# A change to a kernel

A Trainium2 kernel in raw Bass. Each change is traced through the code before it is run; then its result is given, and at the end why.

## The inputs

From the reference program:

~~~python
kernel_name = 'mk_perceiver_d1_seqx_r8_d2a0ea'
~~~

The reference program's inputs, by name, type and shape:

~~~text
x: float32 [128, 32, 128]
ctx_768: float32 [128, 257, 96]
L0_xattn_Wq: float32 [128, 1024]
L0_xattn_Wk: float32 [96, 1024]
L0_xattn_Wv: float32 [96, 1024]
L0_xattn_Wo: float32 [1024, 128]
L0_xattn_bo: float32 [128]
L0_attn_mix_k: float32 [1, 1, 128]
L0_attn_mix_v: float32 [1, 1, 128]
L0_attn_mix_r: float32 [1, 1, 128]
L0_attn_W_key: float32 [128, 128]
L0_attn_W_value: float32 [128, 128]
L0_attn_W_receptance: float32 [128, 128]
L0_attn_W_output: float32 [128, 128]
L0_attn_time_decay: float32 [16]
L0_attn_time_first: float32 [16]
L0_ffn_Wr: float32 [8, 128]
L0_ffn_br: float32 [8]
L0_ffn_W1: float32 [8, 512, 128]
L0_ffn_b1: float32 [8, 512]
L0_ffn_W2: float32 [8, 128, 512]
L0_ffn_b2: float32 [8, 128]
~~~

## The kernel

This version passes the check below. Parts that the changes do not touch are left out, as marked.

~~~python
from contextlib import ExitStack
import concourse.bass as bass
from concourse import mybir
ALU = mybir.AluOpType
ACT = mybir.ActivationFunctionType
AX = mybir.AxisListType
F32 = mybir.dt.float32
F16 = mybir.dt.float16
I32 = mybir.dt.int32
U32 = mybir.dt.uint32
P = 128
EPS = 1e-5
FMAX = 3.4028234663852886e38
def wait(eng, sem, value):
    if isinstance(value, int) and value <= 0:
        return
    eng.wait_ge(sem, value)
class Chain:
    def __init__(self, eng, sem):
        self.eng, self.sem, self.base, self.count = eng, sem, 0, 0
    def at(self, base):
        self.base, self.count = base, 0
    def link(self, ins):
        self.count += 1
        ins.then_inc(self.sem, 1)
        self.eng.wait_ge(self.sem, self.base + self.count)
# ... lines 27 to 29 left out
def perceiver_layer_kernel(nc, x, ctx, Wq, Wk, Wv, Wo, bo, mix_k, mix_v, mix_r, W_key, W_value,
                           W_rec, W_out, decay, first, Wr, br, W1, b1, W2, b2, out):
    B, N, C = x.shape
    _, M, CC = ctx.shape
    HD = Wq.shape[1]
    H = 16
# ... lines 36 to 38 left out
    G = TOK // P
    GB = P // N
    QT = H * N // P
# ... lines 42 to 47 left out
    CT = G // CH
# ... lines 49 to 55 left out
    MG = 2
    MS = MG * GB
    MT = MG * P
# ... lines 59 to 71 left out
    with top:
        bank = [top.enter_context(nc.psum_tensor(f"bank{i}", [P, 512], F32)) for i in range(8)]
        R = sb("R", [P, G, RW])
        X = R[:, :, 0:C]
# ... lines 76 to 85 left out
        stats2 = sb("stats2", [P, MG, 6])
        mv = sb("mv", [P, MG, 2])
# ... lines 88 to 94 left out
        xd = sb("xd", [P, MG, C])
# ... lines 96 to 99 left out
        xm = sb("xm", [P, 2, MT])
        ek = sb("ek", [P, MT])
        er = sb("er", [P, MT])
        er1 = sb("er1", [P, MT])
        esum = sb("esum", [P, MT])
        ekv = sb("ekv", [P, MT])
        fab = sb("fab", [P, 2, MT])
        cs = sb("cs", [P, 2, MS, N + 1])
        sraw = sb("sraw", [P, 2, MT])
        scl = sb("scl", [P, 2, MT])
        sst = sb("sst", [P, 2, MT])
        num = sb("num", [P, MT])
        den = sb("den", [P, MT])
        denm = sb("denm", [P, MT])
        rec = sb("rec", [P, MT])
        oT = sb("oT", [P, MT])
        w2r = sb("w2r", [P, 4, C])
        w2T = sb("w2T", [P, 4, C])
# ... lines 118 to 122 left out
        nlw = sb("nlw", [P, 2])
# ... lines 124 to 126 left out
        iap = sb("iap", [P, N + 1])
        blk = sb("blk", [P, P])
        onesn = sb("onesn", [P, N])
# ... lines 130 to 157 left out
        s_ctxT = sem("s_ctxT")
        s_cT = sem("s_cT")
# ... lines 160 to 170 left out
        s_L12 = sem("s_L12")
# ... lines 172 to 176 left out
        s_Ol = sem("s_Ol")
        s_y = sem("s_y")
        s_res = sem("s_res")
# ... lines 180 to 185 left out
        s_m = {n: sem("m_" + n) for n in ("w", "zero", "stat", "mv", "rs", "rs2", "xd", "xn", "xT", "xc", "k", "v", "r", "ek", "er", "er1", "sum",
# ... lines 187 to 204 left out
        s_f = {n: sem("f_" + n) for n in ("xn", "xT", "xc", "lg", "rt")}
        s_xs = [sem(f"s_xs{u}") for u in range(4)]
        s_store = [sem(f"s_store{u}") for u in range(4)]
        s_t = {n: sem("t_" + n) for n in ("xn", "xT", "xh", "xl", "h", "hr", "hh", "hl", "y", "yb", "out")}
# ... lines 209 to 283 left out
        before = lsb("before", [P, G, E])
# ... lines 285 to 319 left out
        def pe_ctxT(n, s8, s4):
            wait(nc.tensor, s_clo, n + 1)
            wait(nc.tensor, s_cT, n)
            wait(nc.tensor, s_L12, n - 2)
# ... lines 324 to 328 left out
        def pe_scores(n, par, b, s4, tiles):
            wait(nc.tensor, s_cT, n + 1)
            wait(nc.tensor, s_lcol, n + 1)
            for t in tiles:
                wait(nc.tensor, s_exp, QT * n + 1 if t == 3 else QT * (n - 1) + (t or 3) + 1)
# ... lines 334 to 338 left out
        def pe_q(k, c, tok, b=3, free=None):
            wait(nc.tensor, s_ql, k if free is None else free)
            for hh in range(QT):
                h = QT * c + hh
# ... lines 343 to 346 left out
        def pe_pv(n, par, s8, gp, b, pairs):
            wait(nc.tensor, s_Ol, n)
            k = 0
            for w, p, s in ((chi, Th, s_Th), (clo, Th, None), (chi, Tl, s_Tl)):
                for c in range(MC):
                    if s is not None:
                        wait(nc.tensor, s, MC * n + c + 1)
                    nc.tensor.matmul(bank[6][0:CC, :], w[:, s8, c, :], p[:, par, c, :], start=(k == 0), stop=False)
                    k += 1
            wait(nc.tensor, s_L12, n + 1)
            if b == 0:
                wait(nc.tensor, s_z[gp], 16 * QT * pairs)
            for t in range(QT):
# ... lines 360 to 371 stand in the diff
            for t in range(QT):
                last = nc.tensor.transpose(bank[4 + c][:, t * P:(t + 1) * P], Pn[:, par, t, c * P:(c + 1) * P],
                                           identf[:, :])
            last.then_inc(s_T, 1)
        def exists(n, last=B):
# ... lines 377 to 384 stand in the diff
                if (j + 1) % GB == 0:
                    wait(nc.tensor, s_ql, n + 5)
                pe_scores(n + 1, ((j + 1) // GB) % NP2, (j + 1) % GB, (j + 1) % 4, (0, 1, 2))
# ... lines 388 to 393 stand in the diff
                pe_pv(n - 1, (j - 1) % NP2, (j - 1) % NC8, ((j - 1) // GB) % NP2, (j - 1) % GB,
                      it + 1 + (j - 1) // NC8)
            if exists(n + 2):
# ... lines 397 to 404 stand in the diff
                wait(nc.tensor, s_pn, n + 1)
                pe_probsT(n, n_par(j), 0)
            pe_mix(it, j, n)
            if exists(n):
                pe_probsT(n, n_par(j), 1)
        def chunk(it, back):
# ... lines 411 to 428 stand in the diff
            else:
# ... lines 430 to 472 stand in the diff
            n, g, jj, gp = where(it, j)
            if exists(n - 1):
                wait(nc.scalar, s_PV, n - 2)
                for c in range(MC):
                    wait(nc.scalar, s_T, MC * (n - 1) + c + 1)
# ... lines 478 to 480 left out
            for t in range(QT):
                if exists(n + 1):
                    if t == 0:
                        wait(nc.scalar, s_elo, n)
                    wait(nc.scalar, s_nmax, QT * (n + 1) + t + 1)
                    nc.scalar.activation(Pe[:, n_par(j + 1), t, :], bank[SB[t]][:, 0:M], ACT.Exp,
                                         bias=nmax[:, n_par(j + 1), t:t + 1],
                                         accum_out=sums[:, n_par(j + 1), t:t + 1]).then_inc(s_exp, 1)
                if t == 2 and exists(n + 5):
# ... lines 490 to 496 stand in the diff
            act_mix(it, j)
        def act_cT(n, s4):
            wait(nc.scalar, s_ctxT, n + 1)
# ... lines 500 to 513 stand in the diff
                wait(nc.scalar, s_m["xm"], 2 * c)
                wait(nc.scalar, s_m["dx"], c + 1)
# ... lines 516 to 528 stand in the diff
                nc.scalar.activation(er[:, :], bank[3][:, 0:MT], ACT.Exp, scale=-1.0).then_inc(s_m["er"], 1)
                wait(nc.scalar, s_m["dm"], c)
                wait(nc.scalar, s_m["er"], c + 1)
                nc.scalar.activation(er1[:, :], er[:, :], ACT.Copy, bias=1.0).then_inc(s_m["er1"], 1)
        def q_view(buf, par, c):
            return buf[:, par, :, c * P:(c + 1) * P].rearrange("p b (h t) -> p h b t", h=QT)
        def act_q(k, par, c, b=3):
            wait(nc.scalar, s_q, k + 1)
            wait(nc.scalar, s_S, QT * (k - c) - QT * GB)
            nc.scalar.activation(q_view(qh, par, c), bank[b][0:CC, :].rearrange("p (h b t) -> p h b t", h=QT, b=GB),
                                 ACT.Copy).then_inc(s_qh, 1)
        def dve_q(k, par, c, b=3):
            wait(nc.vector, s_qh, k + 1)
            nc.vector.tensor_tensor(q_view(ql, par, c), bank[b][0:CC, :].rearrange("p (h b t) -> p h b t", h=QT, b=GB),
# ... lines 543 to 649 stand in the diff
                .then_inc(s_cT, 1)
        def pool_prep(n, s8, par, b):
            wait(nc.gpsimd, s_PV, n - 7)
            nc.gpsimd.tensor_tensor(chi[:, s8, :, :], raw[:, par, b, :, :],
                                    one[:, 0:1].unsqueeze(2).broadcast_to([P, MC, CC]), ALU.mult)\
                .then_inc(s_chi, 1)
            wait(nc.gpsimd, s_chi, n + 1)
            nc.gpsimd.tensor_tensor(clo[:, s8, :, :], raw[:, par, b, :, :], chi[:, s8, :, :], ALU.subtract)\
                .then_inc(s_clo, 1)
        def pool_last(n, s4):
            wait(nc.gpsimd, s_S, QT * (n - 3))
            nc.gpsimd.tensor_copy(cT[:, s4, :, MC * P:M], c256T[:, :, bass.ds(n, 1)]).then_inc(s_lcol, 1)
        def pool_step(it, j):
            n, g, jj, gp = where(it, j)
            if exists(n + 1):
                wait(nc.gpsimd, s_rs, n + 2)
                wait(nc.gpsimd, s_T, MC * n)
                par = n_par(j + 1)
                nc.gpsimd.tensor_tensor(Pn[:, par, :, :], Pe[:, par, :, :],
                                        rsum[:, par, :].unsqueeze(2).broadcast_to([P, QT, M]), ALU.mult)\
# ... lines 670 to 672 left out
                lastcol = Pn[:, par, :, LAST:M].rearrange("p t o -> p (t o)")
                e12 = e12p[:, par, 0:LR].rearrange("p (r t) -> p r t", t=QT)
                nc.gpsimd.tensor_tensor(e12[:, 0:R3:2, :], lastcol.unsqueeze(1).broadcast_to([P, 2, QT]),
                                        one[:, 0:1].unsqueeze(2).broadcast_to([P, 2, QT]), ALU.mult).then_inc(s_ehi, 1)
                wait(nc.gpsimd, s_ehi, n + 2)
                nc.gpsimd.tensor_tensor(e12[:, 1, :], lastcol, e12[:, 0, :], ALU.subtract).then_inc(s_elo, 1)
            if exists(n + 4):
                if (j + 4) % GB == 0:
                    wait(nc.gpsimd, s_ctx[((j + 4) // GB) % NP2], 16 * (it + 1 + ((j + 4) // GB - ((j + 4) // GB) % NP2) // NP2))
                pool_prep(n + 4, (j + 4) % NC8, ((j + 4) // GB) % NP2, (j + 4) % GB)
# ... lines 683 to 697 stand in the diff
                wait(nc.gpsimd, s_m["rs"], r + 3)
                nc.gpsimd.tensor_tensor(rsq[:, :], rs0[:, :], rs0[:, :], ALU.mult).then_inc(s_m["rs"], 1)
                wait(nc.gpsimd, s_m["rs"], r + 4)
                nc.gpsimd.tensor_tensor(rsv[:, :], rsq[:, :], rsv[:, :], ALU.mult).then_inc(s_m["rs"], 1)
# ... lines 702 to 765 stand in the diff
        def over_seqs(a):
            return a.unsqueeze(1).broadcast_to([P, MS, N])
        def over_tiles(eng, step, routed=True):
            def block(it):
                pack = eng.value_load(pk[0:1, bass.ds(it, 1)], min_val=0, max_val=E ** NV - 1) if routed else None
# ... lines 771 to 774 left out
            with eng.Fori(3, NT // UN) as it:
# ... lines 776 to 779 left out
        def dve_stats(k):
            nc.vector.bn_stats(stats[:, bass.ds(k, 1), :].rearrange("p o s -> p (o s)"),
                               X[:, bass.ds(k, 1), :].rearrange("p o c -> p (o c)")).then_inc(s_ln, 1)
        def dve_var(chain, base):
            chain.at(base + G)
            nc.vector.wait_ge(chain.sem, base + G)
            chain.mark(nc.vector.tensor_tensor(tmpv[:, :], stats[:, :, 1], stats[:, :, 4], ALU.add))
            chain.mark(nc.vector.tensor_tensor(std[:, :], stats[:, :, 1], stats[:, :, 4], ALU.subtract))
            chain.link(nc.vector.tensor_tensor(rst[:, :], stats[:, :, 2], stats[:, :, 5], ALU.add))
# ... lines 789 to 791 left out
        def dve_rstd(chain, phase):
            nc.vector.tensor_tensor(varp[:, :], varp[:, :], tmpv[:, :], ALU.add).then_inc(s_var, 1)
# ... lines 794 to 815 left out
        def _(sp):
            GX = G // 4
            for i in range(4):
                sp.dma_start(X[:, GX * i:GX * (i + 1), :], xt_dram[:, GX * i:GX * (i + 1), :]).then_inc(s_x[i], 16)
            sp.dma_start(wq_r[:, :], Wq).then_inc(s_w, 16)
            sp.dma_start(wk_r[:, :], Wk).then_inc(s_w, 16)
            sp.dma_start(wv_r[:, :], Wv).then_inc(s_w, 16)
            sp.dma_start(wo_r[:, :, :], Wo.rearrange("(a p) c -> p a c", p=P)).then_inc(s_w, 16)
            sp.dma_start(bob[:, :], bo.rearrange("(o c) -> o c", o=1).broadcast_to([P, C])).then_inc(s_bo, 16)
            sp.dma_start(c256[:, :], ctx[:, LAST, :]).then_inc(s_c256, 16)
            def load_ctx(g, par):
                b0 = GB * g
                wait(sp, s_clo, GB * (g - 1))
                sp.dma_start(raw[:, par, :, 0:MC, :], ctx_main[:, bass.ds(b0, GB), :, :]).then_inc(s_ctx[par], 16)
            def load_z(g, par):
                wait(sp, s_PV, GB * (g - 1))
                for t in range(QT):
                    sp.dma_start(Z[t:LR:QT, par, :, t, :], zdram[:, bass.ds(GB * g, GB), :]).then_inc(s_z[par], 16)
            load_ctx(0, 0)
            load_ctx(1, 1)
            sp.wait_ge(s_ch, 2)
            for r, part in enumerate((c256h, c256h, c256l)):
                sp.dma_start(zdram[r], part[:, :]).then_inc(s_zd, 16)
            sp.wait_ge(s_zd, 16 * R3)
            sp.wait_ge(s_raw0, 2)
            load_z(0, 0)
            load_z(1, 1)
            for i, w in enumerate((W_key, W_value, W_rec, W_out)):
                sp.dma_start(w2r[:, i, :], w).then_inc(s_w2, 16)
            for i, m in enumerate((mix_k, mix_v, mix_r)):
                sp.dma_start(mix[:, i:i + 1], col(m)).then_inc(s_w2, 16)
            for i, v in enumerate((decay, first)):
                for a in range(HS):
                    sp.dma_start(dcy[a:P:HS, i:i + 1], v.rearrange("(h o) -> h o", o=1)).then_inc(s_w2, 16)
            with sp.Fori(1, G // 2) as i:
# ... lines 851 to 857 stand in the diff
            sp.dma_start(b2b[:, :, 0:C], b2.rearrange("(o e) d -> o e d", o=1).broadcast_to([P, E, C])).then_inc(s_w3, 16)
            sp.wait_ge(s_ftab, 8)
            sp.dma_start(sorted_rows.rearrange("(t p) c -> p t c", p=P),
                         fill[:, :].unsqueeze(1).broadcast_to([P, NT, RW])).then_inc(s_fill, 16)
            for e in range(E):
                sp.dma_start(w1r[:, e, :, :], W1[e].rearrange("(f p) d -> p f d", p=P)).then_inc(s_w3r, 16)
                sp.dma_start(w2fr[:, e, :], W2[e]).then_inc(s_w3r, 16)
            sp.wait_ge(s_sorted, 16 * G)
            def load_tile(s, u):
                wait(sp, s_t["xn"], s - UN + 1)
                wait(sp, s_t["yb"], s - UN + 1)
                sp.dma_start(xs[:, u, :], sorted_rows[bass.ds(P * s, P), :]).then_inc(s_xs[u], 16)
            for u in range(UN):
                load_tile(u, u)
            with sp.Fori(1, NT // UN) as i:
                for u in range(UN):
                    load_tile(UN * i + u, u)
            for u in range(UN):
                sp.wait_ge(s_store[u], 16 * (NT // UN))
        @block.gpsimd
        def _(pool):
# ... lines 879 to 891 left out
            nc.gpsimd.tensor_tensor(c256l[:, :], c256[:, :], c256h[:, :], ALU.subtract).then_inc(s_ch, 1)
# ... lines 893 to 897 left out
            for b in range(GB - 1):
                pool_last(b, b)
            pool.wait_ge(s_bo, 16)
            for i in range(CH):
                pool.wait_ge(s_xn1, i + 1)
                xc = X[:, CT * i:CT * (i + 1), :]
                nc.gpsimd.tensor_tensor(xc, xc, bob[:, :].unsqueeze(1).broadcast_to([P, CT, C]), ALU.add)\
                    .then_inc(s_bo, 1)
            nc.gpsimd.iota(tt[:, :], pattern=[[1, N + 1]], base=0, channel_multiplier=0,
                           allow_small_or_imprecise_dtypes=True).then_inc(s_tab, 1)
            nc.gpsimd.memset(onesn[:, :], 1.0).then_inc(s_tab, 1)
            nc.gpsimd.memset(blk[:, :], 1.0).then_inc(s_tab, 1)
            pool.wait_ge(s_tab, 3)
            bv = blk[:, :].rearrange("p (h a) -> p h a", a=HS)
            nc.gpsimd.affine_select(out=bv, in_=bv, compare_op=ALU.is_ge, fill=0.0, base=0,
                                    pattern=[[-HS, H], [0, HS]], channel_multiplier=1).then_inc(s_tab, 1)
            pool.wait_ge(s_tab, 4)
            nc.gpsimd.affine_select(out=bv, in_=bv, compare_op=ALU.is_ge, fill=0.0, base=HS - 1,
                                    pattern=[[HS, H], [0, HS]], channel_multiplier=-1).then_inc(s_tab, 1)
            nc.gpsimd.memset(xT33[:, :, 0:1], 0.0).then_inc(s_m["zero"], 1)
            nc.gpsimd.memset(cs[:, :, :, 0:1], 0.0).then_inc(s_m["zero"], 1)
            for i, value in enumerate((EPS, -0.5, 1.5)):
# ... lines 920 to 926 stand in the diff
            nc.gpsimd.memset(onesh[:, :], 1.0).then_inc(s_ftab, 1)
            nc.gpsimd.memset(onesr[:, :], 1.0).then_inc(s_ftab, 1)
            nc.gpsimd.memset(b2b[:, :, C:C + 1], 0.0).then_inc(s_ftab, 1)
            nc.gpsimd.memset(fill[:, :], 0.0).then_inc(s_ftab, 1)
            nc.gpsimd.iota(kk[:, :, :], pattern=[[0, E], [P, G]], base=0, channel_multiplier=0,
# ... lines 932 to 935 left out
            nc.gpsimd.iota(fill[:, C:C + 1], pattern=[[1, 1]], base=FAR, channel_multiplier=1,
                           allow_small_or_imprecise_dtypes=True).then_inc(s_ftab, 1)
            nc.gpsimd.iota(R[:, :, C], pattern=[[P, G]], base=0, channel_multiplier=1,
# ... lines 939 to 947 left out
            for g in range(G):
                nc.gpsimd.indirect_dma_start(sorted_rows, bass.IndirectOffsetOnAxis(ap=pos[:, g:g + 1], axis=0),
# ... lines 950 to 969 left out
        def _(act):
# ... lines 971 to 993 left out
            nc.scalar.activation(w2T[:, :, :].rearrange("p a c -> p (a c)"), bank[3][:, :], ACT.Copy).then_inc(s_w2Tc, 1)
            act.wait_ge(s_w2, 16 * (7 + 2 * HS))
            nc.scalar.activation(nlw[:, :], dcy[:, :], ACT.Exp).then_inc(s_texp, 1)
# ... lines 997 to 1007 left out
            for i in range(CH):
                act.wait_ge(s_f["xT"], i + 1)
                wait(act, s_f["rt"], i - 1)
                nc.scalar.activation(x3T[:, i % 2, :], bank[4 * (i % 2)][:, :], ACT.Copy).then_inc(s_f["xc"], 1)
# ... lines 1012 to 1017 left out
            def act_tile(it, u, expert):
# ... lines 1019 to 1029 left out
                if exists(s + 2, NT):
                    wait(act, s_t["h"], s + 1)
                    wait(act, s_t["xT"], s + 3)
# ... lines 1033 to 1039 left out
        def _(pe):
# ... lines 1041 to 1055 left out
            for k in range(CH):
                wait(pe, s_abl, k - 1)
                for a in range(4):
# ... lines 1059 to 1062 left out
                    else:
                        last = nc.tensor.matmul(bank[2 + k % 2][0:CC, a * C:(a + 1) * C], wvT[lo:lo + D, pair, :],
# ... lines 1065 to 1069 left out
                if k >= CH - QT:
                    pe.wait_ge(s_abl, 4)
                    c = k - (CH - QT)
# ... lines 1073 to 1077 left out
            pe.wait_ge(s_ql, QT)
            pe.wait_ge(s_w2, 16 * (7 + 2 * HS))
            for a in range(4):
                last = nc.tensor.transpose(bank[3][:, a * P:(a + 1) * P], w2r[:, a, :], identf[:, :])
            last.then_inc(s_w2T, 1)
            pe.wait_ge(s_w2Tc, 1)
# ... lines 1084 to 1090 stand in the diff
            drain_mix(pe_step)
            pe.wait_ge(s_smallT, 3)
            for i in range(CH + 1):
                if i < CH:
                    pe.wait_ge(s_f["xn"], i + 1)
                    wait(pe, s_f["xc"], i - 1)
                    pe_norm_T(i % 2, 4 * (i % 2), s_f["xT"])
                if i:
                    k = i - 1
                    pe.wait_ge(s_f["xc"], k + 1)
# ... lines 1101 to 1118 left out
            def pe_tile(it, u, expert):
# ... lines 1120 to 1132 left out
                if exists(s + 2, NT):
                    wait(pe, s_t["xn"], s + 3)
                    wait(pe, s_t["xl"], s + 1)
                    nc.tensor.transpose(bank[v][:, 0:P], xsn[:, v, :], identf[:, :]).then_inc(s_t["xT"], 1)
# ... lines 1137 to 1149 left out
        def _(dve):
            def dve_tables():
                dve.wait_ge(s_w2, 16 * (7 + 2 * HS))
                nc.vector.tensor_scalar(omm[:, :], mix[:, 0:1], -1.0, 1.0, ALU.mult, ALU.add).then_inc(s_tdve, 1)
                dve.wait_ge(s_texp, 1)
                nc.vector.tensor_scalar(nlw2[:, :], nlw[:, :], -1.0, None, ALU.mult).then_inc(s_tdve, 1)
                dve.wait_ge(s_texp, 2)
                nc.vector.reciprocal(iap[:, :], apw[:, :]).then_inc(s_tdve, 1)
                dve.wait_ge(s_w2Tc, 1)
                dve.wait_ge(s_tdve, 3)
                nc.vector.tensor_scalar(wka[:, :], w2T[:, 0, :], mix[:, 0:1], None, ALU.mult).then_inc(s_m["w"], 1)
                nc.vector.tensor_scalar(wkb[:, :], w2T[:, 0, :], omm[:, :], None, ALU.mult).then_inc(s_m["w"], 1)
# ... lines 1162 to 1170 left out
            nc.vector.tensor_copy(c256T[:, :, :].rearrange("p s b -> p (s b)"), bankh[7][0:CC, 0:2 * B]).then_inc(s_lastc, 1)
            for k in range(CH):
# ... lines 1173 to 1176 left out
                if k < 4:
                    nc.vector.scalar_tensor_tensor(heads(Alo, k), bank[2 + k % 2][:, 0:4 * CC].rearrange("p (a c) -> p a c", a=4),
                                                   SCALE, heads(Ahi, k), ALU.mult, ALU.subtract).then_inc(s_abl, 1)
                else:
                    nc.vector.tensor_tensor(heads(Blo, k - 4), bank[2 + k % 2][0:CC, :].rearrange("p (a c) -> p a c", a=4),
                                            heads(Bhi, k - 4), ALU.subtract).then_inc(s_abl, 1)
                dve.wait_ge(s_x1h, k + 1)
                nc.vector.tensor_tensor(x1l[:, T * k:T * (k + 1)], bank[4 + k % 2][:, :], x1h[:, T * k:T * (k + 1)],
                                        ALU.subtract).then_inc(s_x1l, 1)
# ... lines 1186 to 1196 left out
            nc.vector.tensor_copy(R[:, :, C + 1], mean[:, :]).then_inc(s_row, 1)
            nc.vector.tensor_copy(R[:, :, C + 2], rst[:, :]).then_inc(s_row, 1)
            dve.wait_ge(s_w3, 32)
            for i in range(-2, CH):
                if i + 2 < CH:
                    wait(dve, s_f["xT"], i + 1)
# ... lines 1203 to 1254 left out
            def dve_tile(it, u, expert):
# ... lines 1256 to 1262 left out
                if exists(s + 3, NT):
                    v, w = (u + 1) % 2, (u + 3) % UN
                    wait(dve, s_xs[w], 16 * (it + 1 + (u + 3) // UN))
                    wait(dve, s_t["xT"], s + 2)
                    nc.vector.tensor_scalar(xsn[:, v, :], xs[:, w, 0:C], xs[:, w, C + 1:C + 2], xs[:, w, C + 2:C + 3],
                                            ALU.subtract, ALU.mult).then_inc(s_t["xn"], 1)
# ... lines 1269 to 1304 left out
~~~

## The check

Each version is built for the chip and then run in the instruction-level simulator with its race detector on. The run must end, and the outputs must be finite and agree with the reference within bounds. A version can fail by a data race, a semaphore race, a deadlock, NaN or inf, wrong values, a read of memory that it has not written, or a refusal by the build. The simulator fills memory that was never written with NaN and refuses most reads of bytes that still belong to an earlier tile.

## Change 1, to the kernel above

~~~diff
--- before.py
+++ after.py
@@ -360,12 +360,12 @@
                 last = nc.tensor.matmul(bank[6][0:CC, t * P:(t + 1) * P], Z[:, gp, b, t, :], L12[:, par, :],
                                         start=False, stop=(t == QT - 1))
             last.then_inc(s_PV, 1)
-        def pe_y(g, gp):
-            wait(nc.tensor, s_Ol, GB * (g + 1))
-            for h in range(H):
+        def pe_y(n, part, par):
+            wait(nc.tensor, s_res, n - 5)
+            for h in range(part * QT, part * QT + QT):
                 for k, (o, w) in enumerate(((Oh, Bhi), (Oh, Blo), (Ol, Bhi))):
-                    last = nc.tensor.matmul(bank[7][:, 512 - C:512], o[:, gp, h, :], w[:, h, :],
-                                            start=(h == 0 and k == 0), stop=(h == H - 1 and k == 2))
+                    last = nc.tensor.matmul(bank[7][:, 512 - C:512], o[:, par, h, :], w[:, h, :],
+                                            start=(h == part * QT and k == 0), stop=(h == part * QT + QT - 1 and k == 2))
             last.then_inc(s_y, 1)
         def pe_probsT(n, par, c):
             wait(nc.tensor, s_Tl, MC * (n - 1) + c + 1)
@@ -377,8 +377,6 @@
             return not isinstance(n, int) or 0 <= n < last
         def pe_step(it, j):
             n, g, jj, gp = where(it, j)
-            if jj == 2 and exists(g - 1, G):
-                wait(nc.tensor, s_res, g)
             if exists(n + 2):
                 pe_ctxT(n + 2, (j + 2) % NC8, (j + 2) % 4)
             if exists(n + 1):
@@ -388,6 +386,10 @@
             if exists(n + 5):
                 pe_mix_free(it, j)
                 pe_q(n + 5, (j + 1) % GB, bass.ds(P * (g + 1 + (jj + 1) // GB), P))
+            if exists(n - 5):
+                if jj == 1:
+                    wait(nc.tensor, s_Ol, GB * g)
+                pe_y(n, (jj + 3) % GB, gp if jj == 0 else 1 - gp)
             if exists(n + 1):
                 pe_scores(n + 1, ((j + 1) // GB) % NP2, (j + 1) % GB, (j + 1) % 4, (3,))
             if exists(n - 1):
@@ -397,8 +399,6 @@
                 wait(nc.tensor, s_cT, n + 3)
             else:
                 wait(nc.tensor, s_L12, min(n, B))
-            if jj == 1 and exists(g - 1, G):
-                pe_y(g - 1, 1 - gp)
             if exists(n):
                 wait(nc.tensor, s_elo, n + 1)
                 nc.tensor.transpose(bankh[7][:, 0:P], e12p[:, n_par(j), :], ident[:, :]).then_inc(s_left, 1)
@@ -411,18 +411,18 @@
             c = it - back
             return c if exists(c, MCH) else None
         def pe_mix_free(it, j):
-            if j == 5 and chunk(it, 1) is not None:
-                wait(nc.tensor, s_m["xc"], it)
-            if j == 6 and chunk(it, 1) is not None:
-                wait(nc.tensor, s_m["ek"], it)
-            if j == -1 and chunk(it, 2) is not None:
+            if j == 0 and chunk(it, 2) is not None:
+                wait(nc.tensor, s_m["xc"], it - 1)
+            if j == 1 and chunk(it, 2) is not None:
+                wait(nc.tensor, s_m["ek"], it - 1)
+            if j == 1 and chunk(it, 3) is not None:
+                wait(nc.tensor, s_m["res"], it - 2)
+            if j == 2 and chunk(it, 2) is not None:
                 wait(nc.tensor, s_m["esum"], it - 1)
-            if j == 0 and chunk(it, 2) is not None:
+            if j == 3 and chunk(it, 2) is not None:
                 wait(nc.tensor, s_m["ekv"], it - 1)
-            if j == 1 and chunk(it, 2) is not None:
+            if j == 4 and chunk(it, 2) is not None:
                 wait(nc.tensor, s_m["er"], it - 1)
-            if j == 2 and chunk(it, 3) is not None:
-                wait(nc.tensor, s_m["res"], it - 2)
         def pe_mix_bank(it, j, n):
             if exists(n + 5):
                 wait(nc.tensor, s_ql, n + 6)
@@ -430,43 +430,43 @@
                 wait(nc.tensor, s_ql, B)
                 pe_mix_free(it, j)
         def pe_mix(it, j, n):
-            if j == 4 and chunk(it, 1) is not None:
-                c = it - 1
+            if j == -1 and chunk(it, 2) is not None:
+                c = it - 2
                 pe_mix_bank(it, j, n)
                 wait(nc.tensor, s_m["xn"], c + 1)
                 for t in range(MG):
                     last = nc.tensor.transpose(bank[3][:, t * P:(t + 1) * P], xn2[:, t, :], identf[:, :])
                 last.then_inc(s_m["xT"], 1)
-            if j == 5 and chunk(it, 1) is not None:
-                c = it - 1
+            if j == 0 and chunk(it, 2) is not None:
+                c = it - 2
                 pe_mix_bank(it, j, n)
                 wait(nc.tensor, s_m["xc"], c + 1)
                 nc.tensor.matmul(bank[3][:, 0:MT], wka[:, :], xT33[:, :, 1:N + 1], start=True, stop=False)
                 nc.tensor.matmul(bank[3][:, 0:MT], wkb[:, :], xT33[:, :, 0:N], start=False, stop=True)\
                     .then_inc(s_m["k"], 1)
-            if j == 6 and chunk(it, 1) is not None:
-                c = it - 1
-                pe_mix_bank(it, j, n)
-                wait(nc.tensor, s_m["ek"], c + 1)
-                nc.tensor.matmul(bank[3][:, 0:MT], blk[:, :], ek[:, :], start=True, stop=True).then_inc(s_m["sum"], 1)
-            if j == -1 and chunk(it, 2) is not None:
-                c = it - 2
-                pe_mix_bank(it, j, n)
-                wait(nc.tensor, s_m["xm"], 2 * c + 1)
-                nc.tensor.matmul(bank[3][:, 0:MT], w2T[:, 1, :], xm[:, 0, :], start=True, stop=True).then_inc(s_m["v"], 1)
-            if j == 0 and chunk(it, 2) is not None:
-                c = it - 2
-                pe_mix_bank(it, j, n)
-                wait(nc.tensor, s_m["xm"], 2 * c + 2)
-                nc.tensor.matmul(bank[3][:, 0:MT], w2T[:, 2, :], xm[:, 1, :], start=True, stop=True).then_inc(s_m["r"], 1)
-            if j == 1 and chunk(it, 3) is not None:
+            if j == 0 and chunk(it, 3) is not None:
                 c = it - 3
                 pe_mix_bank(it, j, n)
                 wait(nc.tensor, s_m["o"], c + 1)
                 for t in range(MG):
-                    last = nc.tensor.matmul(bank[3][:, t * P:(t + 1) * P], oT[:, t * P:(t + 1) * P], w2T[:, 3, :],
-                                            start=True, stop=True)
+                    last = nc.tensor.matmul(bank[3][:, MT + t * P:MT + (t + 1) * P], oT[:, t * P:(t + 1) * P],
+                                            w2T[:, 3, :], start=True, stop=True)
                 last.then_inc(s_m["y"], 1)
+            if j == 1 and chunk(it, 2) is not None:
+                c = it - 2
+                pe_mix_bank(it, j, n)
+                wait(nc.tensor, s_m["ek"], c + 1)
+                nc.tensor.matmul(bank[3][:, 0:MT], blk[:, :], ek[:, :], start=True, stop=True).then_inc(s_m["sum"], 1)
+            if j == 2 and chunk(it, 2) is not None:
+                c = it - 2
+                pe_mix_bank(it, j, n)
+                wait(nc.tensor, s_m["xm"], 2 * c + 1)
+                nc.tensor.matmul(bank[3][:, 0:MT], w2T[:, 1, :], xm[:, 0, :], start=True, stop=True).then_inc(s_m["v"], 1)
+            if j == 3 and chunk(it, 2) is not None:
+                c = it - 2
+                pe_mix_bank(it, j, n)
+                wait(nc.tensor, s_m["xm"], 2 * c + 2)
+                nc.tensor.matmul(bank[3][:, 0:MT], w2T[:, 2, :], xm[:, 1, :], start=True, stop=True).then_inc(s_m["r"], 1)
         def n_par(j):
             return j % NP2
         def act_step(it, j):
@@ -490,7 +490,7 @@
                     act_q(n + 5, (gp + 1 + (jj + 1) // GB) % NP2, (j + 1) % GB)
             if exists(n - 1):
                 if (j - 1) % GB == 0:
-                    wait(nc.scalar, s_y, g - 1)
+                    wait(nc.scalar, s_y, GB * (g - 1))
                 wait(nc.scalar, s_PV, n)
                 nc.scalar.activation(Oh[:, ((j - 1) // GB) % NP2, :, ((j - 1) % GB) * N:((j - 1) % GB + 1) * N],
                                      bank[6][0:CC, :].rearrange("p (h t) -> p h t", h=H), ACT.Copy).then_inc(s_Oh, 1)
@@ -500,14 +500,14 @@
             nc.scalar.activation(cT[:, s4, :, 0:MC * P], bankh[7][0:CC, 0:2 * MC * P].rearrange("p (s m) -> p s m", s=2),
                                  ACT.Copy).then_inc(s_cT, 1)
         def act_mix(it, j):
-            if j == 4 and chunk(it, 1) is not None:
-                c = it - 1
+            if j == -1 and chunk(it, 2) is not None:
+                c = it - 2
                 wait(nc.scalar, s_m["k"], c)
                 wait(nc.scalar, s_m["xm"], 2 * c)
                 wait(nc.scalar, s_m["xT"], c + 1)
                 nc.scalar.activation(xT33[:, :, 1:N + 1], time(bank[3][:, 0:MT]), ACT.Copy).then_inc(s_m["xc"], 1)
-            if j == 5 and chunk(it, 1) is not None:
-                c = it - 1
+            if j == 0 and chunk(it, 2) is not None:
+                c = it - 2
                 wait(nc.scalar, s_m["ekv"], c)
                 wait(nc.scalar, s_m["k"], c + 1)
                 nc.scalar.activation(ek[:, :], bank[3][:, 0:MT], ACT.Exp).then_inc(s_m["ek"], 1)
@@ -516,13 +516,13 @@
                 for k in range(2):
                     last = nc.scalar.activation(mdx[:, k, :], dx[:, :], ACT.Copy, scale=mix[:, 1 + k:2 + k])
                 last.then_inc(s_m["mdx"], 1)
-            if j == 6 and chunk(it, 1) is not None:
-                c = it - 1
+            if j == 1 and chunk(it, 2) is not None:
+                c = it - 2
                 wait(nc.scalar, s_m["dn"], c)
                 wait(nc.scalar, s_m["fab"], 2 * c)
                 wait(nc.scalar, s_m["sum"], c + 1)
                 nc.scalar.activation(esum[:, :], bank[3][:, 0:MT], ACT.Copy).then_inc(s_m["esum"], 1)
-            if j == 0 and chunk(it, 2) is not None:
+            if j == 3 and chunk(it, 2) is not None:
                 c = it - 2
                 wait(nc.scalar, s_m["er1"], c)
                 wait(nc.scalar, s_m["r"], c + 1)
@@ -543,107 +543,123 @@
                                     q_view(qh, par, c), ALU.subtract).then_inc(s_ql, 1)
         def dve_step(it, j):
             n, g, jj, gp = where(it, j)
-            moments = jj == 2 and exists(g - 1, G)
-            if moments:
-                wait(nc.vector, s_res, g)
-                wait(nc.vector, s_m["mv"], g - 2)
-                wait(nc.vector, s_m["xd"], it - (1 if j == 2 else 0))
             for kind, t in (("max", 0), ("max", 1), ("low", 0), ("max", 2), ("low", 1), ("max", 3)):
                 if kind == "low" and exists(n - 1):
+                    if t == 1:
+                        dve_stat_waits(it, j, n, g, jj)
                     wait(nc.vector, s_Th, MC * (n - 1) + t + 1)
                     nc.vector.tensor_tensor(Tl[:, n_par(j - 1), t, :], bank[4 + t][:, :], Th[:, n_par(j - 1), t, :],
                                             ALU.subtract).then_inc(s_Tl, 1)
+                if t == 3:
+                    if not exists(n - 1):
+                        dve_stat_waits(it, j, n, g, jj)
+                    dve_stat(it, j, g, jj, gp)
+                    dve_mix_a(it, j)
                 if kind == "max" and exists(n + 1):
                     wait(nc.vector, s_S, QT * (n + 1) + t + 1)
                     nc.vector.tensor_reduce(nmax[:, n_par(j + 1), t:t + 1], bank[SB[t]][:, 0:M], AX.X, ALU.max,
                                             negate=True).then_inc(s_nmax, 1)
-                if kind == "max" and t == 0 and moments:
-                    nc.vector.bn_stats(stats2[:, 1 - gp, :],
-                                       X[:, bass.ds(g - 1, 1), :].rearrange("p o c -> p (o c)")).then_inc(s_m["stat"], 1)
+            if jj == 1 and exists(g - 2, G):
+                wait(nc.vector, s_m["stat"], g - 1)
             if exists(n + 5):
                 dve_q(n + 5, (gp + 1 + (jj + 1) // GB) % NP2, (j + 1) % GB)
+            if jj == 1 and exists(g - 2, G):
+                nc.vector.bn_aggr(mv[:, gp, :], stats2[:, gp, :]).then_inc(s_m["mv"], 1)
+            dve_mix_b(it, j)
             if exists(n + 1):
                 wait(nc.vector, s_exp, QT * (n + 2))
                 wait(nc.vector, s_pn, n)
                 nc.vector.reciprocal(rsum[:, n_par(j + 1), :], sums[:, n_par(j + 1), :]).then_inc(s_rs, 1)
+            if exists(n - 5):
+                wait(nc.vector, s_y, n - 4)
+                tile = X[:, bass.ds(g - (2 if jj == 0 else 1), 1), :].rearrange("p o c -> p (o c)")
+                nc.vector.tensor_tensor(tile, tile, bank[7][:, 512 - C:512], ALU.add).then_inc(s_res, 1)
             if exists(n):
                 wait(nc.vector, s_left, n + 1)
                 wait(nc.vector, s_PV, n - 1)
                 nc.vector.tensor_copy(L12[:, n_par(j), :], bankh[7][:, 0:P]).then_inc(s_L12, 1)
-            if jj == 1 and exists(g - 1, G):
-                wait(nc.vector, s_y, g)
-                tile = X[:, bass.ds(g - 1, 1), :].rearrange("p o c -> p (o c)")
-                nc.vector.tensor_tensor(tile, tile, bank[7][:, 512 - C:512], ALU.add).then_inc(s_res, 1)
-            if moments:
-                wait(nc.vector, s_m["stat"], g)
             if exists(n - 1):
                 wait(nc.vector, s_Oh, n)
                 sl = (slice(None), ((j - 1) // GB) % NP2, slice(None), slice(((j - 1) % GB) * N, ((j - 1) % GB + 1) * N))
                 nc.vector.tensor_tensor(Ol[sl], bank[6][0:CC, :].rearrange("p (h t) -> p h t", h=H), Oh[sl],
                                         ALU.subtract).then_inc(s_Ol, 1)
-            if moments:
-                nc.vector.bn_aggr(mv[:, 1 - gp, :], stats2[:, 1 - gp, :]).then_inc(s_m["mv"], 1)
-            dve_mix(it, j)
-        def dve_mix(it, j):
-            if j == 2 and chunk(it, 3) is not None:
+            dve_mix_end(it, j)
+        def dve_stat_waits(it, j, n, g, jj):
+            if jj == 1 and exists(g - 2, G):
+                wait(nc.vector, s_res, GB * (g - 1))
+                wait(nc.vector, s_m["mv"], g - 3)
+                wait(nc.vector, s_m["xd"], it - 1)
+            if j == 1 and chunk(it, 3) is not None:
+                wait(nc.vector, s_m["res"], it - 2)
+        def dve_stat(it, j, g, jj, gp):
+            if jj == 1 and exists(g - 2, G):
+                nc.vector.bn_stats(stats2[:, gp, :],
+                                   X[:, bass.ds(g - 2, 1), :].rearrange("p o c -> p (o c)")).then_inc(s_m["stat"], 1)
+            if j == 1 and chunk(it, 3) is not None:
                 c = it - 3
-                wait(nc.vector, s_m["res"], c + 1)
                 for t in range(MG):
                     nc.vector.bn_stats(stats[:, bass.ds(MG * c + t, 1), :].rearrange("p o s -> p (o s)"),
                                        X[:, bass.ds(MG * c + t, 1), :].rearrange("p o c -> p (o c)")).then_inc(s_m["stat3"], 1)
-            if j == -1 and chunk(it, 2) is not None:
+        def dve_scans(c, k, half):
+            wait(nc.vector, s_m["st"], 2 * c - 1 + k)
+            wait(nc.vector, s_m["fab"], 2 * c + 1 + k)
+            for b in range(half * MS // 2, (half + 1) * MS // 2):
+                last = nc.vector.tensor_tensor_scan(cs[:, 1 - k, b, 1:N + 1], onesn[:, :],
+                                                    fab[:, 1 - k, b * N:(b + 1) * N], 0.0, ALU.mult, ALU.add)
+            last.then_inc(s_m["cs"], 1)
+        def dve_state(c, k):
+            wait(nc.vector, s_m["sst"], 2 * c)
+            wait(nc.vector, s_m["st"], 2 * c + 1 + k)
+            nc.vector.tensor_scalar(scl[:, 1 - k, :], sraw[:, 1 - k, :], -FMAX, FMAX, ALU.max, ALU.min)\
+                .then_inc(s_m["scl"], 1)
+            wait(nc.vector, s_m["scl"], 2 * c + 1 + k)
+            nc.vector.scalar_tensor_tensor(sst[:, 1 - k, :], sraw[:, 1 - k, :], FMAX, scl[:, 1 - k, :],
+                                           ALU.is_le, ALU.mult).then_inc(s_m["sst"], 1)
+        def dve_mix_a(it, j):
+            if j in (3, 4) and chunk(it, 2) is not None:
+                dve_scans(it - 2, j - 3, 0)
+            if j in (5, 6) and chunk(it, 2) is not None:
+                dve_state(it - 2, j - 5)
+        def dve_mix_b(it, j):
+            if j in (3, 4) and chunk(it, 2) is not None:
+                dve_scans(it - 2, j - 3, 1)
+            if j == 5 and chunk(it, 2) is not None:
+                c = it - 2
+                wait(nc.vector, s_m["dm"], c)
+                wait(nc.vector, s_m["esum"], c + 1)
+                wait(nc.vector, s_m["sst"], 2 * c + 1)
+                nc.vector.scalar_tensor_tensor(den[:, :], esum[:, :], nlw[:, 1:2], sst[:, 1, :], ALU.mult, ALU.add)\
+                    .then_inc(s_m["dn"], 1)
+                wait(nc.vector, s_m["rec"], c)
+                wait(nc.vector, s_m["er1"], c + 1)
+                wait(nc.vector, s_m["dn"], c + 1)
+                nc.vector.scalar_tensor_tensor(denm[:, :], den[:, :], 1e-6, er1[:, :], ALU.max, ALU.mult)\
+                    .then_inc(s_m["dm"], 1)
+            if j == 6 and chunk(it, 2) is not None:
+                c = it - 2
+                wait(nc.vector, s_m["o"], c)
+                wait(nc.vector, s_m["sst"], 2 * c + 2)
+                nc.vector.scalar_tensor_tensor(num[:, :], ekv[:, :], nlw[:, 1:2], sst[:, 0, :], ALU.mult, ALU.add)\
+                    .then_inc(s_m["num"], 1)
+            if j == -1 and chunk(it, 3) is not None:
+                c = it - 3
+                wait(nc.vector, s_m["o"], c)
+                wait(nc.vector, s_m["dm"], c + 1)
+                nc.vector.reciprocal(rec[:, :], denm[:, :]).then_inc(s_m["rec"], 1)
+        def dve_mix_end(it, j):
+            if j == 0 and chunk(it, 3) is not None:
+                c = it - 3
+                wait(nc.vector, s_m["y"], c + 1)
+                xc = X[:, bass.ds(MG * c, MG), :]
+                nc.vector.tensor_tensor(xc, xc, bank[3][:, MT:2 * MT].rearrange("p (t c) -> p t c", t=MG), ALU.add)\
+                    .then_inc(s_m["res"], 1)
+            if j == 2 and chunk(it, 2) is not None:
                 c = it - 2
                 wait(nc.vector, s_m["fab"], 2 * c)
                 wait(nc.vector, s_m["num"], c)
                 wait(nc.vector, s_m["ek"], c + 1)
                 wait(nc.vector, s_m["v"], c + 1)
                 nc.vector.tensor_tensor(ekv[:, :], ek[:, :], bank[3][:, 0:MT], ALU.mult).then_inc(s_m["ekv"], 1)
-            if j in (1, 2) and chunk(it, 2) is not None:
-                c, k = it - 2, j - 1
-                wait(nc.vector, s_m["st"], 2 * c)
-                wait(nc.vector, s_m["fab"], 2 * c + k + 1)
-                for b in range(MS):
-                    last = nc.vector.tensor_tensor_scan(cs[:, k, b, 1:N + 1], onesn[:, :], fab[:, k, b * N:(b + 1) * N],
-                                                        0.0, ALU.mult, ALU.add)
-                last.then_inc(s_m["cs"], 1)
-            if j == 1 and chunk(it, 3) is not None:
-                c = it - 3
-                wait(nc.vector, s_m["y"], c + 1)
-                xc = X[:, bass.ds(MG * c, MG), :]
-                nc.vector.tensor_tensor(xc, xc, bank[3][:, 0:MT].rearrange("p (t c) -> p t c", t=MG), ALU.add)\
-                    .then_inc(s_m["res"], 1)
-            if j == 3 and chunk(it, 2) is not None:
-                c = it - 2
-                wait(nc.vector, s_m["sst"], 2 * c)
-                for k in range(2):
-                    wait(nc.vector, s_m["st"], 2 * c + k + 1)
-                    nc.vector.tensor_scalar(scl[:, k, :], sraw[:, k, :], -FMAX, FMAX, ALU.max, ALU.min)\
-                        .then_inc(s_m["scl"], 1)
-                wait(nc.vector, s_m["num"], c)
-                for k in range(2):
-                    wait(nc.vector, s_m["scl"], 2 * c + k + 1)
-                    nc.vector.scalar_tensor_tensor(sst[:, k, :], sraw[:, k, :], FMAX, scl[:, k, :],
-                                                   ALU.is_le, ALU.mult).then_inc(s_m["sst"], 1)
-            if j == 4 and chunk(it, 2) is not None:
-                c = it - 2
-                wait(nc.vector, s_m["dm"], c)
-                wait(nc.vector, s_m["esum"], c + 1)
-                wait(nc.vector, s_m["sst"], 2 * c + 2)
-                nc.vector.scalar_tensor_tensor(den[:, :], esum[:, :], nlw[:, 1:2], sst[:, 1, :], ALU.mult, ALU.add)\
-                    .then_inc(s_m["dn"], 1)
-                wait(nc.vector, s_m["o"], c)
-                nc.vector.scalar_tensor_tensor(num[:, :], ekv[:, :], nlw[:, 1:2], sst[:, 0, :], ALU.mult, ALU.add)\
-                    .then_inc(s_m["num"], 1)
-                wait(nc.vector, s_m["rec"], c)
-                wait(nc.vector, s_m["er1"], c + 1)
-                wait(nc.vector, s_m["dn"], c + 1)
-                nc.vector.scalar_tensor_tensor(denm[:, :], den[:, :], 1e-6, er1[:, :], ALU.max, ALU.mult)\
-                    .then_inc(s_m["dm"], 1)
-            if j == 5 and chunk(it, 2) is not None:
-                c = it - 2
-                wait(nc.vector, s_m["o"], c)
-                wait(nc.vector, s_m["dm"], c + 1)
-                nc.vector.reciprocal(rec[:, :], denm[:, :]).then_inc(s_m["rec"], 1)
         def dve_cT(n, s4):
             wait(nc.vector, s_ctxT, n + 1)
             nc.vector.tensor_copy(cT[:, s4, :, 0:MC * P], bankh[7][0:CC, 0:2 * MC * P].rearrange("p (s m) -> p s m", s=2))\
@@ -683,15 +699,12 @@
                 pool_last(n + 4, (j + 4) % 4)
             pool_mix(it, j)
         def pool_mix(it, j):
-            if j == 3 and chunk(it, 1) is not None:
+            if j == 5 and chunk(it, 1) is not None:
                 c = it - 1
+                r = 6 * c
                 wait(nc.gpsimd, s_m["mv"], MG * (c + 1))
                 wait(nc.gpsimd, s_m["xn"], c)
-                wait(nc.gpsimd, s_m["xT"], c)
-                r = 6 * c
                 nc.gpsimd.tensor_tensor(vep[:, :], mv[:, :, 1], consts[:, 0, :], ALU.add).then_inc(s_m["rs"], 1)
-                nc.gpsimd.tensor_tensor(xd[:, :, :], X[:, bass.ds(MG * c, MG), :],
-                                        mv[:, :, 0:1].broadcast_to([P, MG, C]), ALU.subtract).then_inc(s_m["xd"], 1)
                 wait(nc.gpsimd, s_m["rs"], r + 1)
                 nc.gpsimd.tensor_tensor(rs0[:, :], vep[:, :], consts[:, 1, :], ALU.pow).then_inc(s_m["rs"], 1)
                 nc.gpsimd.tensor_tensor(rsv[:, :], vep[:, :], consts[:, 1, :], ALU.mult).then_inc(s_m["rs"], 1)
@@ -702,64 +715,71 @@
                 wait(nc.gpsimd, s_m["rs"], r + 5)
                 nc.gpsimd.tensor_tensor(rsc[:, :], rsv[:, :], consts[:, 2, :], ALU.add).then_inc(s_m["rs"], 1)
                 wait(nc.gpsimd, s_m["rs"], r + 6)
+                wait(nc.gpsimd, s_m["xT"], c)
                 nc.gpsimd.tensor_tensor(rst2[:, :], rs0[:, :], rsc[:, :], ALU.mult).then_inc(s_m["rs2"], 1)
+            if j == 6 and chunk(it, 1) is not None:
+                c = it - 1
+                nc.gpsimd.tensor_tensor(xd[:, :, :], X[:, bass.ds(MG * c, MG), :],
+                                        mv[:, :, 0:1].broadcast_to([P, MG, C]), ALU.subtract).then_inc(s_m["xd"], 1)
                 wait(nc.gpsimd, s_m["rs2"], c + 1)
                 wait(nc.gpsimd, s_m["xd"], c + 1)
                 nc.gpsimd.tensor_tensor(xn2[:, :, :], xd[:, :, :], rst2[:, :].unsqueeze(2).broadcast_to([P, MG, C]),
                                         ALU.mult).then_inc(s_m["xn"], 1)
-            if j == 5 and chunk(it, 1) is not None:
-                c = it - 1
+            if j == -1 and chunk(it, 2) is not None:
+                c = it - 2
                 wait(nc.gpsimd, s_m["mdx"], c)
                 wait(nc.gpsimd, s_m["xc"], c + 1)
                 nc.gpsimd.tensor_tensor(time(dx[:, :]), xT33[:, :, 1:N + 1], xT33[:, :, 0:N], ALU.subtract)\
                     .then_inc(s_m["dx"], 1)
-            if j == 6 and chunk(it, 1) is not None:
-                c = it - 1
+            if j == -1 and chunk(it, 3) is not None:
+                c = it - 3
+                wait(nc.gpsimd, s_m["y"], c)
+                wait(nc.gpsimd, s_m["num"], c + 1)
+                wait(nc.gpsimd, s_m["rec"], c + 1)
+                nc.gpsimd.tensor_tensor(oT[:, :], num[:, :], rec[:, :], ALU.mult).then_inc(s_m["o"], 1)
+            if j == 0 and chunk(it, 2) is not None:
+                c = it - 2
                 wait(nc.gpsimd, s_m["v"], c)
                 wait(nc.gpsimd, s_m["r"], c)
                 wait(nc.gpsimd, s_m["mdx"], c + 1)
                 for k in range(2):
                     nc.gpsimd.tensor_tensor(time(xm[:, k, :]), time(mdx[:, k, :]), xT33[:, :, 0:N], ALU.add)\
                         .then_inc(s_m["xm"], 1)
-            if j == 0 and chunk(it, 2) is not None:
-                c = it - 2
-                wait(nc.gpsimd, s_m["cs"], 2 * c)
+            if j == 1 and chunk(it, 2) is not None:
+                c = it - 2
+                wait(nc.gpsimd, s_m["cs"], 4 * c)
+                wait(nc.gpsimd, s_m["esum"], c + 1)
+                nc.gpsimd.tensor_tensor(time(fab[:, 1, :]), time(esum[:, :]), over_seqs(iap[:, 1:N + 1]), ALU.mult)\
+                    .then_inc(s_m["fab"], 1)
+            if j == 2 and chunk(it, 2) is not None:
+                c = it - 2
                 wait(nc.gpsimd, s_m["ekv"], c + 1)
                 nc.gpsimd.tensor_tensor(time(fab[:, 0, :]), time(ekv[:, :]), over_seqs(iap[:, 1:N + 1]), ALU.mult)\
                     .then_inc(s_m["fab"], 1)
-                wait(nc.gpsimd, s_m["esum"], c + 1)
-                nc.gpsimd.tensor_tensor(time(fab[:, 1, :]), time(esum[:, :]), over_seqs(iap[:, 1:N + 1]), ALU.mult)\
-                    .then_inc(s_m["fab"], 1)
-            if j in (1, 2) and chunk(it, 2) is not None:
-                c, k = it - 2, j - 1
+            if j in (3, 4) and chunk(it, 2) is not None:
+                c, k = it - 2, 4 - j
                 wait(nc.gpsimd, s_m["sst"], 2 * c)
-                wait(nc.gpsimd, s_m["cs"], 2 * c + k + 1)
+                wait(nc.gpsimd, s_m["cs"], 4 * c + 2 * (j - 2))
                 nc.gpsimd.tensor_tensor(time(sraw[:, k, :]), cs[:, k, :, 0:N], over_seqs(apw[:, 0:N]), ALU.mult)\
                     .then_inc(s_m["st"], 1)
-            if j == 6 and chunk(it, 2) is not None:
-                c = it - 2
-                wait(nc.gpsimd, s_m["y"], c)
-                wait(nc.gpsimd, s_m["num"], c + 1)
-                wait(nc.gpsimd, s_m["rec"], c + 1)
-                nc.gpsimd.tensor_tensor(oT[:, :], num[:, :], rec[:, :], ALU.mult).then_inc(s_m["o"], 1)
         LIT = B // 8
         def pipeline(eng, step):
-            for i in range(3):
+            for i in range(4):
                 for j in range(-1, 7):
                     step(i, j)
-            with eng.Fori(3, LIT - 1) as it:
+            with eng.Fori(4, LIT - 1) as it:
                 for j in range(-1, 7):
                     step(it, j)
             for j in range(-1, 7):
                 step(LIT - 1, j)
-            for j in range(-1, 2):
+            for j in range(-1, 5):
                 step(LIT, j)
         def drain_mix(step):
-            for j in range(2, 7):
+            for j in range(5, 7):
                 step(LIT, j)
             for j in range(-1, 7):
                 step(LIT + 1, j)
-            for j in range(-1, 3):
+            for j in range(-1, 2):
                 step(LIT + 2, j)
         def time(a):
             return a.rearrange("p (s n) -> p s n", n=N)
@@ -851,7 +871,7 @@
                 for par in range(NP2):
                     load_ctx(2 * i + par, par)
                     load_z(2 * i + par, par)
-            sp.wait_ge(s_res, G)
+            sp.wait_ge(s_res, GB * G)
             sp.dma_start(wrr[:, :], Wr).then_inc(s_small, 16)
             sp.dma_start(b1r[:, :], b1.rearrange("e (f p) -> (e f) p", p=P)).then_inc(s_small, 16)
             sp.dma_start(brb[:, :], br.rearrange("(o e) -> o e", o=1).broadcast_to([P, E])).then_inc(s_w3, 16)
@@ -920,7 +940,7 @@
                 nc.gpsimd.memset(consts[:, i, :], value).then_inc(s_m["zero"], 1)
             pool.wait_ge(s_m["zero"], 5)
             pipeline(nc.gpsimd, pool_step)
-            pool.wait_ge(s_res, G)
+            pool.wait_ge(s_res, GB * G)
             nc.gpsimd.iota(desc[:, :], pattern=[[-1, E]], base=E, channel_multiplier=0,
                            allow_small_or_imprecise_dtypes=True).then_inc(s_m["zero"], 1)
             nc.gpsimd.memset(tri[:, :], 1.0).then_inc(s_ftab, 1)
@@ -1084,7 +1104,7 @@
             pe.wait_ge(s_tab, 5)
             pe.wait_ge(s_m["w"], 2)
             pipeline(nc.tensor, pe_step)
-            pe.wait_ge(s_res, G)
+            pe.wait_ge(s_res, GB * G)
             pe.wait_ge(s_small, 32)
             nc.tensor.transpose(bank[0][:, 0:E], wrr[:, :], identf[0:E, 0:E])
             nc.tensor.transpose(bank[0][:, E:E + E * FC], b1r[:, :], identf[0:E * FC, 0:E * FC]).then_inc(s_smallT, 1)
~~~

### Trace

1. Diff, in order.
- `pe_y`: one 16-head group per tile becomes four parts of QT heads, each with `start`/`stop` in `bank[7][:, 512 - C:512]`; it waits `s_res >= n - 5`.
- `pe_step`: the `jj == 2` wait on `s_res` goes. `pe_y` moves from after the `s_cT, n + 3` wait to just after `pe_q(n + 5)`.
- `pe_mix_free`, `pe_mix`: new j slots; the W_out product moves to bank 3 columns MT to 2·MT.
- ACT: `s_y` becomes `GB * (g - 1)`; mix slots shift.
- DVE: statistics move to `jj == 1` for tile g-2; the residual add runs each step, before the `L12` copy; scans run in halves; `rec`, `num`, `den` move.
- Pool: norm at j = 5 and 6; `fab` order swaps; `sraw` takes slot 1 first.
- `pipeline` and `drain_mix` bounds shift; the final waits become `GB * G`.

2. Part numbering, with n = 8·it + j and GB = QT = 4 (P/N = 4 gives H·N/P = 4). At n = 5 (g = 1, jj = 1), part 0 of tile 0 reads slot `1 - gp` = 0. At n = 8 (g = 2, jj = 0), part 3 reads slot `gp` = 0 and adds to `X[g - 2]` = tile 0. The last part is n - 5 = B - 1 at n = B + 4, which is `step(LIT, 4)`, the new end of `pipeline`. `s_res` ends at B = GB·G. The counts agree.

3. Do repeated adds to one X tile race? Part k's `pe_y` waits `s_res >= n - 5`, and DVE then waits `s_y >= n - 4`, so each add follows the previous one's completion. Closed. For `Oh`, ACT at `jj == 1` waits `s_y >= 4(g - 1)`, all parts of tile g-2, before reusing slot gp. `Ol` follows through `s_Oh`. Closed.

4. Statistics. At jj = 1, `bn_stats` of tile g-2 waits `s_res >= 4(g - 1)`, reached at step 4g. The slot is gp, the parity of g-2. `mv >= g - 3` covers the earlier use of the slot, and `xd >= it - 1` covers the Pool reader of chunk it-2. Pool at j = 5 wants `mv >= 2·it`, which DVE reaches in that same step without needing Pool's later work. Closed.

5. Scans. `fab[1]` comes first (2c+1), then `fab[0]` (2c+2); DVE with k = 0 takes slot 1. Two halves for each of two slots give 4c+2 and 4c+4, and Pool waits `4 * c + 2 * (j - 2)` at j = 3 and 4. The `cs` guards 2c-1 and 2c count the old slot 1 and slot 0 reads. `dve_state` drops the wait on `num`, but the `ekv` write at j = 2 waits `num >= c`. Closed.

6. Ends of the loop. `chunk(it, 3)` with c = LIT - 1 falls at it = LIT + 2, j = -1, 0, 1: `rec`, then y with the residual add, then `stat3`. `drain_mix` ends with `range(-1, 2)`. The Fori from 4 keeps it-3 ≥ 1. Nothing is missing.

7. Can the new mix order deadlock? At j = -1: xT (PE), xc (ACT), dx (Pool), while rec (DVE) leads to oT (Pool). At j = 0 PE does k, then y after `o`; ACT does ek; DVE adds y at the end. Each wait points to an earlier slot or to an engine that does not wait back. No cycle is found.

8. Bank 7 has other users: `bankh[7][0:CC, 0:2*MC*P]` for ctxT (read by the cT copy) and `bankh[7][:, 0:P]` for the e12 transpose (read by `L12`). Is the moved `pe_y` ordered against the cT(n+2) copy? In step n PE issues `pe_ctxT(n + 2)`; the copy then waits `s_ctxT >= n + 3` and reads bank 7. Before `pe_y`, PE waits in `pe_scores(n + 1, ..., (0, 1, 2))` for `s_cT >= n + 2` and `s_exp` at most 4n + 4, both earlier copies and exponentials; in `pe_q` for `s_ql >= n + 5`, from step n - 1; and for `s_res >= n - 5`, also from step n - 1. `s_cT >= n + 3` is waited for only after `pe_pv`. So the PE write to bank 7, columns 512-C on, over all partitions, is unordered with a copy reading partitions 0 to CC of that bank. The line that calls the copy is left out, but no earlier PE wait names its completion.

9. Is the residual read ordered against the e12 transpose? After `pe_y`, PE passes scores tile 3, `pe_pv(n - 1)` (needing `s_Tl`, issued earlier in DVE's step), `s_cT` and `s_elo >= n + 1`, then writes `bankh[7][:, 0:P]`. DVE's add waits `s_y`, reads `bank[7][:, 512 - C:512]`, and only then waits `s_left`. None of PE's waits covers that add. Before the change, the add came after the `s_left` wait, and PE waited `s_res` at `jj == 2` before its next bank 7 write; both orderings are gone.

10. Bank 3 has the same shape: at j = 0 PE issues the k product into columns 0:MT, ACT's `ek` reads them, and PE writes y into columns MT:2·MT after waiting only `s_m["o"]`. The columns are disjoint but the bank is one.

11. Does disjointness of columns save these? The Trainium skill's PSUM page says that a TensorE write and a ScalarE or VectorE access to one bank and quadrant at the same time collide even at disjoint columns, and asks for semaphores by bank and quadrant. All these pairs share quadrants.

12. Weighing: values, counts and progress hold, and no unwritten read was found. Three bank pairs have lost their ordering, with the cT copy against `pe_y` recurring in nearly every step and the residual read against the e12 transpose close behind. The forecast is a PSUM bank conflict, reported as a data race. The doubt left is whether the detector judges PSUM by bytes, under which the disjoint columns would pass.

Verdict before the run: it fails with a data race (chance of passing: 36 in 100).

### Result

The version failed with a data race.

~~~text
PsumBankConflict: PSUM bank conflict (core 0): PE WRITE(bank7) and the earlier Activation READ(bank7) both use PSUM bank 7, partitions 0-31, and nothing orders them: the earlier instruction is Activation instruction #81 and engine PE is only synchronized with Activation instructions through #78.
Prior Instruction I-1969 : ACT Activation wait:S[s_ctxT]>=8 out=[dt.float16@cT_set+1548:[[2064, 96], [258, 2], [1, 256]]] in=[dt.float16@bank7_set:[[1024, 96], [1, 512]], 0, 1, 0] func=ActivationFunctionType.Copy  update:S[s_cT]++1
Current Instruction I-4547 :  PE Matmult wait:S[s_Ol]>=4 out=[dt.float32@bank7_set+384:[[512, 128], [1, 128]]] in=[dt.float16@Bhi_set:[[2048, 96], [1, 128]], dt.float16@Oh_set:[[4096, 96], [1, 128]]] start_tensor_calc=True stop_tensor_calc=False tile_size=(128, 128) tile_position=(0, 0) 
~~~

## Trying a fix

Step 8 found it: the matmul waiting `s_Ol` >= 4 is `pe_y` at n = 5; Activation #81 is that step's cT copy, PE knowing only #78. Both wait branches must precede `pe_y`. Steps 9 and 10 need `s_res`, `ek` waits; `er` needs one at j = -1 for the drain.

~~~diff
--- before.py
+++ after.py
@@ -387,4 +387,8 @@
                 pe_mix_free(it, j)
                 pe_q(n + 5, (j + 1) % GB, bass.ds(P * (g + 1 + (jj + 1) // GB), P))
+            if exists(n + 2):
+                wait(nc.tensor, s_cT, n + 3)
+            else:
+                wait(nc.tensor, s_L12, min(n, B))
             if exists(n - 5):
                 if jj == 1:
@@ -396,10 +400,7 @@
                 pe_pv(n - 1, (j - 1) % NP2, (j - 1) % NC8, ((j - 1) // GB) % NP2, (j - 1) % GB,
                       it + 1 + (j - 1) // NC8)
-            if exists(n + 2):
-                wait(nc.tensor, s_cT, n + 3)
-            else:
-                wait(nc.tensor, s_L12, min(n, B))
             if exists(n):
                 wait(nc.tensor, s_elo, n + 1)
+                wait(nc.tensor, s_res, n - 4)
                 nc.tensor.transpose(bankh[7][:, 0:P], e12p[:, n_par(j), :], ident[:, :]).then_inc(s_left, 1)
                 wait(nc.tensor, s_pn, n + 1)
@@ -412,4 +413,6 @@
             return c if exists(c, MCH) else None
         def pe_mix_free(it, j):
+            if j == -1 and chunk(it, 3) is not None:
+                wait(nc.tensor, s_m["er"], it - 2)
             if j == 0 and chunk(it, 2) is not None:
                 wait(nc.tensor, s_m["xc"], it - 1)
@@ -449,4 +452,6 @@
                 pe_mix_bank(it, j, n)
                 wait(nc.tensor, s_m["o"], c + 1)
+                if chunk(it, 2) is not None:
+                    wait(nc.tensor, s_m["ek"], it - 1)
                 for t in range(MG):
                     last = nc.tensor.matmul(bank[3][:, MT + t * P:MT + (t + 1) * P], oT[:, t * P:(t + 1) * P],
~~~

Bank 7 becomes one chain: ctxT, cT copy, `pe_y`, residual add, e12 transpose, `L12` copy, next ctxT. DVE reaches the add without PE work later than scores tile 3, so `s_res` >= n - 4 should not deadlock. In bank 3 y follows `ek`, guarded for the last chunk, and xT follows `er`. The remaining risk is a hidden conflict in SBUF or the drain, or a cycle through left-out lines; passing looks more likely. Chance of passing: 77 in 100.

The patched version passed the check.

The run confirms that the bank 7 and bank 3 orders now stand and that nothing deadlocks in the simulator; the patched version was not run on a chip. The patch cures the fault. It gives up the overlap of `pe_y` with the `cT` copy and that of the e12 transpose with the residual add. The `s_res`, `ek` and `er` waits were not tested alone, so the run does not prove each one necessary.

## Why change 1 failed

The deciding rule, shown by the message and stated in the Trainium skill's PSUM page, is that bank and 32-partition quadrant count, not bytes. Before the change, `pe_y` came after `wait(nc.tensor, s_cT, n + 3)`, or after the `s_L12` wait in its `else` branch. On a chip an overlap would raise a PSUM collision and can corrupt the read, by that page, so the fault is harmful there (not run).

The trace in hindsight. The forecast was right. Step 8 decided it: it names the very pair, and the message confirms that no left-out line orders it, which that step partly assumed. Step 11's rule is confirmed, settling step 12's doubt about bytes.

Two details are false. Step 9, "both orderings are gone": only the first, the add after the `s_left` wait, is gone; PE's `s_res` wait at `jj == 2` went too, but the next `pe_ctxT` still waits `s_L12 >= n + 1`, whose copy follows the add. The e12 pair that it names does stand. Step 10, "after waiting only `s_m["o"]`": `pe_mix_bank` also waits `s_ql` at n + 6, or B with `xc`; neither covers `ek`, so that bank 3 conflict is likely (not run).

The trace names no `er` read left open in the drain: the `er` wait sits at j = 4, where `pe_mix` has no product, so after `exists(n + 5)` ends it is not reached. Step 6's "Nothing is missing" therefore holds for the slots but not for this wait. The trace also misses the tail of bank 7: once `exists(n + 2)` ends, at n = B - 1 for example, no wait before the moved `pe_y` covers the `L12` copy of step n - 1. Step 12's "Three bank pairs" is thus too few. The patched version has a wait for each of these pairs; the run did not show them one by one. The counts in steps 2 to 6 recompute.

To carry over. When a matmul into a shared PSUM bank is moved earlier, list every other engine's access to that bank in the 32-partition quadrants that the matmul writes. Check that waits, direct or through another engine, still order each access before or after the matmul, even where the columns are disjoint.
